# A change to a kernel

A Trainium2 kernel in raw Bass. Each change is traced through the code before it is run; then its result is given, and at the end why.

## The inputs

The reference program's inputs, by name, type and shape:

~~~text
x: float32 [32, 256, 64, 64]
L0_tok_ln_q_w: float32 [256]
L0_tok_ln_q_b: float32 [256]
L0_tok_Wq: float32 [256, 256]
L0_tok_ln_kv_w: float32 [256]
L0_tok_ln_kv_b: float32 [256]
L0_tok_Wkv: float32 [512, 256]
L0_tok_proj_w: float32 [256, 256]
L0_tok_proj_b: float32 [256]
L0_attn_ln_gamma: float32 [256]
L0_attn_ln_beta: float32 [256]
L0_attn_W_qkv: float32 [768, 256]
L0_attn_W_gate: float32 [256, 256]
L0_attn_b_gate: float32 [256]
L0_attn_W_final: float32 [256, 256]
L0_attn_b_final: float32 [256]
L0_ffn_router_w1: float32 [256, 128]
L0_ffn_router_b1: float32 [128]
L0_ffn_router_w2: float32 [128, 6]
L0_ffn_router_b2: float32 [6]
L0_ffn_expert_w1: float32 [6, 256, 256]
L0_ffn_expert_b1: float32 [6, 256]
L0_ffn_expert_w2: float32 [6, 256, 256]
L0_ffn_expert_b2: float32 [6, 256]
L0_ffn_expert_w3: float32 [6, 256, 256]
L0_ffn_expert_b3: float32 [6, 256]
~~~

## The kernel

This version passes the check below. Parts that the changes do not touch are left out, as marked.

~~~python
from contextlib import ExitStack
import concourse.bass as bass
from concourse import mybir
F32 = mybir.dt.float32
ALU = mybir.AluOpType
ACT = mybir.ActivationFunctionType
AX = mybir.AxisListType
P = 128
STRIDE = 4
HEADS = 8
EPS = 1e-5
EXPERTS = 6
# ... lines 13 to 15 left out
def build(nc, x, wq_t, wkv, proj_t, wqkv_t, wgate_t, wfinal_t, vecs, ident_in, masks_in,
          rw1, rb1, rw2, rb2, ew1, eb1, ew2, eb2, ew3, eb3, out):
    NB, C, LOC, N2 = x.shape
    CH = C // P
    PIX = LOC * N2
    LH = LOC // P
    D = C // HEADS
    HPC = P // D
    GROUPS = PIX // P
    LPG = LOC // GROUPS
    QUARTERS = 4
    GPQ = GROUPS // QUARTERS
    PAIRS = GROUPS // 2
    GPH = GROUPS // 2
    LPQ = LOC // QUARTERS
# ... lines 31 to 33 left out
    def at(index, per, n):
        return index * per + n
    def wait(eng, sem, value):
        if not (isinstance(value, int) and value <= 0):
            eng.wait_ge(sem, value)
# ... lines 39 to 49 left out
    def layer_stats(dve, src, n, tmp, mean_var, step, signal):
# ... lines 51 to 54 left out
        dve.tensor_tensor(squares, tmp[:, 0:n, 2], tmp[:, 0:n, 5], ALU.add)
        step(dve.tensor_tensor(diff, tmp[:, 0:n, 1], tmp[:, 0:n, 4], ALU.subtract))
        dve.scalar_tensor_tensor(mean_var[:, :, 0], diff, 0.5, tmp[:, 0:n, 4], ALU.mult, ALU.add)
        step(dve.scalar_tensor_tensor(mean_var[:, :, 1], diff, C / 4.0, diff, ALU.mult, ALU.mult))
        step(dve.tensor_tensor(squares, squares, mean_var[:, :, 1], ALU.add))
        dve.tensor_scalar(mean_var[:, :, 1], squares, 1.0 / C, EPS, ALU.mult, ALU.add).then_inc(signal, 1)
    with ExitStack() as whole:
        def sem(name):
            return whole.enter_context(nc.semaphore(name))
        setup_loads = sem("setup_loads")
        x_loaded = [sem(f"x_loaded{q}") for q in range(QUARTERS)]
# ... lines 66 to 68 left out
        feats_summed = sem("feats_summed")
# ... lines 70 to 80 left out
        agg_made, agg_taken = sem("agg_made"), sem("agg_taken")
        proj_made, h0_ready = sem("proj_made"), sem("h0_ready")
        t_chain, r_chain = sem("tokenizer_vector_steps"), sem("feats_vector_steps")
        h0_var, h0_rstd, h0_twice = sem("h0_var"), sem("h0_rstd"), sem("h0_twice")
# ... lines 85 to 91 stand in the diff
        vs_ready = sem("vs_ready")
        ao_made, ao_taken = sem("ao_made"), sem("ao_taken")
        fin_made, u_var, u_rstd, h1_ready = sem("fin_made"), sem("u_var"), sem("u_rstd"), sem("h1_ready")
        a_chain = sem("attention_vector_steps")
# ... lines 96 to 100 left out
        def halved(bank):
            return banks[bank][:, :].rearrange("p (a b) -> p a b", a=2)
        with ExitStack() as one:
            X = sb(one, "x_image", CH, PIX)
# ... lines 105 to 112 left out
            headmask = sb(one, "head_mask", HPC)
            qscale = sb(one, "head_mask_scaled", HPC)
            vcol = sb(one, "vectors_cols", len(VECS), CH)
            pb_row, vb_row, bf_row = sb(one, "proj_b_row", C), sb(one, "v_bias_row", C), sb(one, "b_final_row", C)
            bq_col, bqm, bk_col, gb_half = sb(one, "bq_col", CH), sb(one, "bq_masked", HEADS), sb(one, "bk_col", CH), sb(one, "gate_b_halved", CH)
            R = sb(one, "feats", CH, LOC)
# ... lines 119 to 124 left out
            PE_, PR = sb(one, "softmax_exp", 2, LPG, N2), sb(one, "attn_scaled", GROUPS, HEADS)
# ... lines 126 to 129 left out
            QM, K = sb(one, "q_masked", HEADS, LOC), sb(one, "k", CH, LOC)
# ... lines 131 to 152 left out
            QP = PIX // QUARTERS
            def halves_of(w):
                return w.rearrange("(c p) n -> p c n", p=P)
            block = one.enter_context(nc.Block())
            @block.sync
# ... lines 158 to 164 stand in the diff
                    wait(sp, h1_ready, at(a, 1, 1))
                    sp.dma_start(h1_img[a], H1[:, :, :]).then_inc(h1_stored, 16)
                setup = [
                    (raw_wq, halves_of(wq_t)), (raw_wk, halves_of(wkv[0:C, :])), (raw_wv, halves_of(wkv[C:2 * C, :])),
                    (raw_wqkv, halves_of(wqkv_t)), (PW[:, :, :], halves_of(proj_t)), (WG[:, :, :], halves_of(wgate_t)),
                    (WF[:, :, :], halves_of(wfinal_t)), (ident[:, :], ident_in),
                    (pixmask[:, :], masks_in[:, 0:SH]), (headmask[:, :], masks_in[:, SH:SH + HPC]),
# ... lines 172 to 174 left out
                for dst, src in setup:
                    sp.dma_start(dst, src).then_inc(setup_loads, 16)
                with nc.allow_non_contiguous_dma(reason="a few hundred values, once"):
                    for v in range(len(VECS)):
                        sp.dma_start(vcol[:, v, :], vecs[v, :].rearrange("(c p) -> p c", p=P),
                                     allow_slow_non_contiguous=True).then_inc(setup_loads, 16)
                for q in range(QUARTERS):
                    load_quarter(0, q)
                for q in range(QUARTERS):
                    load_quarter(1, q)
                for q in range(QUARTERS):
                    load_quarter(2, q)
                store_h1(0)
                with sp.Fori(3, NB) as t:
                    for q in range(QUARTERS):
# ... lines 190 to 193 left out
                sp.wait_ge(h1_stored, 16 * NB)
            SETUP_LOADS = 16 * (14 + len(VECS))
            @block.tensor
            def _(pe):
# ... lines 198 to 214 left out
                pe.wait_ge(su_v, 15)
                for c in range(CH):
                    for m in range(CH):
                        pe.transpose(halved(4)[:, c, m * P:(m + 1) * P], wtmp[:, m, c * P:(c + 1) * P],
# ... lines 219 to 225 stand in the diff
                            last = pe.transpose(halved(2)[:, l, c * P:(c + 1) * P], R[:, c, l * P:(l + 1) * P], ident[:, :])
                    last.then_inc(r_turned, 1)
                def turn_qn(t):
                    wait(pe, qn_ready, at(t, 1, 1))
                    for c in range(CH):
                        for l in range(LH):
                            last = pe.transpose(halved(3)[:, c, l * P:(l + 1) * P], QNT[:, l, c * P:(c + 1) * P], ident[:, :])
                    last.then_inc(qn_turned, 1)
                def make_q(t):
                    wait(pe, qn_taken, at(t, 1, 1))
                    for m in range(CH):
                        for c in range(CH):
                            last = mm(halved(2)[:, m, :], WQ[:, c, m * P:(m + 1) * P], QN[:, c, :],
                                      start=(c == 0), stop=(c == CH - 1))
                    last.then_inc(q_made, 1)
                def make_g(t, steps):
                    for i in steps:
# ... lines 243 to 249 left out
                        for j in range(2):
                            h = 2 * pair + j
                            last = mm(halved(i % 2)[:, j, :], WKm[:, h, c * P:(c + 1) * P], Q[:, h // HPC, :],
                                      start=True, stop=True)
                        last.then_inc(g_made, 1)
                def pixels(c, g):
                    return X[:, c, g * P:(g + 1) * P]
                def turn_pair(t, p):
                    if p % (PAIRS // QUARTERS) == 0:
                        q = p // (PAIRS // QUARTERS)
# ... lines 260 to 265 left out
                    for j in range(2):
                        for c in range(CH):
                            last = pe.transpose(halved(p % 2)[:, j, c * P:(c + 1) * P], pixels(c, 2 * p + j), ident[:, :])
                    last.then_inc(xt_made, 1)
                def score_pair(t, p):
                    ppq = PAIRS // QUARTERS
                    q = p // ppq
                    if p % ppq == 0 and q >= 2:
                        wait(pe, s_taken, at(t, QUARTERS, q - 1))
# ... lines 275 to 281 left out
                def turn_scores(t, u):
                    wait(pe, e_ready, at(t, 2, u + 1))
                    wait(pe, p_taken, at(t, 2, u))
                    pe.transpose(banks[4][:, 0:P], E[:, u * GPH:(u + 1) * GPH, :].rearrange("p g h -> p (g h)"),
                                 ident[:, :]).then_inc(e_turned, 1)
                def turn_probs(t, u):
                    wait(pe, p_ready, at(t, 2, u + 1))
                    pe.transpose(banks[4][:, 0:P], PE_[:, u, :, :].rearrange("p l n -> p (l n)"),
                                 ident[:, :]).then_inc(p_turned, 1)
                def pool_pixels(t, steps):
                    for i in steps:
                        q, c = i // CH, i % CH
                        if c == 0:
                            wait(pe, p_spread, at(t, QUARTERS, q + 1))
                        if i >= 2:
                            wait(pe, (z_taken_act, z_taken_dve)[i % 2], at(t, QUARTERS, i // 2))
                        elif i == 0:
                            wait(pe, xt_taken, at(t, PAIRS, PAIRS))
                        for g in range(q * GPQ, (q + 1) * GPQ):
                            last = mm(banks[i % 2][:, (g % GPQ) * SH:(g % GPQ + 1) * SH], XT[:, g, c * P:(c + 1) * P],
                                      A[:, g, :, :], start=True, stop=True)
                        last.then_inc(z_made, 1)
                def aggregate(t):
                    wait(pe, z_taken_act, at(t, QUARTERS, QUARTERS))
                    wait(pe, z_taken_dve, at(t, QUARTERS, QUARTERS))
                    for m in range(CH):
                        for j in range(HPC):
                            for c in range(CH):
                                last = mm(halved(4)[:, m, :], WVm[:, c, m * HPC + j, :], Z[:, c, m * HPC + j, :],
                                          start=(j == 0 and c == 0), stop=(j == HPC - 1 and c == CH - 1))
                    last.then_inc(agg_made, 1)
                def project(t):
                    wait(pe, agg_taken, at(t, 1, 1))
                    for l in range(LH):
                        for c in range(CH):
                            last = mm(halved(3)[:, l, :], AG[:, c, l * P:(l + 1) * P], PW[:, c, :],
                                      start=(c == 0), stop=(c == CH - 1))
                    last.then_inc(proj_made, 1)
                def turn_tokens(a, src, ready, turned):
                    for c in range(CH):
                        for l in range(LH):
                            last = pe.transpose(halved(5)[:, c, l * P:(l + 1) * P], src[:, l, c * P:(c + 1) * P], ident[:, :])
# ... lines 324 to 332 left out
                def rows_of(bank, w, first, src, made):
                    for m in range(CH):
                        for c in range(CH):
                            last = mm(halved(bank)[:, m, :], w[:, c, first + m * P:first + (m + 1) * P], src[:, c, :],
                                      start=(c == 0), stop=(c == CH - 1))
                    last.then_inc(made, 1)
                def tokens_of(bank, w, first, src, made):
                    for l in range(LH):
                        for c in range(CH):
                            last = mm(halved(bank)[:, l, :], src[:, c, l * P:(l + 1) * P], w[:, c, first:first + C],
                                      start=(c == 0), stop=(c == CH - 1))
                    last.then_inc(made, 1)
                def attn_q(a):
                    wait(pe, n_taken, at(a, 1, 1))
                    rows_of(5, WA, 0, NT, aq_made)
                def attn_k(a):
                    wait(pe, ao_taken, at(a, CH, 0))
                    rows_of(6, WA, C, NT, ak_made)
# ... lines 351 to 357 stand in the diff
                        wait(pe, ak_taken, at(a, CH, CH))
                    elif h == 1:
                        wait(pe, av_taken, at(a, 1, 1))
                    else:
                        wait(pe, as_exped, at(a, HEADS * LH, (h - 1) * LH))
                    for i in range(LH):
                        last = mm(halved(6 + h % 2)[:, i, :], QM[:, h, i * P:(i + 1) * P], K[:, h // HPC, :],
                                  start=True, stop=True)
                    last.then_inc(as_made, 1)
                def attn_out(a, m):
# ... lines 368 to 372 left out
                    for j in range(HPC):
                        for i in range(LH):
                            last = mm(banks[6 + m][:, 0:LOC], VS[:, i, m * HPC + j, :], EX[:, m * HPC + j, i, :],
                                      start=(j == 0 and i == 0), stop=(j == HPC - 1 and i == LH - 1))
# ... lines 377 to 381 left out
                def image(t, a, more=True):
                    T, B = t is not None, a is not None
                    if T: make_g(t, range(0, 4))
                    if B: turn_h0(a)
                    if T: make_g(t, range(4, 6))
                    if B: turn_n(a)
                    if T: make_g(t, range(6, 8))
                    if B: attn_q(a)
                    for p in range(PAIRS):
# ... lines 391 to 398 stand in the diff
                            if p == 2: attn_gate(a)
                            if 3 <= p < 3 + HEADS: attn_scores(a, p - 3)
                    if T: score_pair(t, PAIRS - 1)
# ... lines 402 to 418 stand in the diff
                make_q(0)
                image(0, None)
                image(1, 0)
                with pe.Fori(2, NB - 1) as t:
                    image(t, t - 1)
                image(NB - 1, NB - 2, more=False)
                image(None, NB - 1)
            @block.scalar
            def _(act):
# ... lines 428 to 430 left out
                def take_qn(t):
                    wait(act, qn_turned, at(t, 1, 1))
                    wait(act, q_made, at(t, 1, 0))
                    copy(QN[:, :, :], halved(3)).then_inc(qn_taken, 1)
                def take_q(t):
                    wait(act, q_made, at(t, 1, 1))
                    wait(act, g_made, at(t, HEADS, 0))
                    for m in range(CH):
                        act.activation(Q[:, m, :], halved(2)[:, m, :], ACT.Identity, bias=bq_col[:, m:m + 1],
                                       scale=float(C) ** -0.5).then_inc(q_taken, 1)
                def take_g(t, i):
                    pair, c = i // CH, i % CH
                    wait(act, g_made, at(t, HEADS, i + 1))
                    wait(act, s_made, at(t, QUARTERS, 0))
                    copy(G[:, c, :, 2 * pair:2 * pair + 2].rearrange("p l h -> p h l"),
                         halved(i % 2)).then_inc(g_taken_act, 1)
                def take_xt(t, p):
                    wait(act, xt_made, at(t, PAIRS, p + 1))
                    if p == 0:
                        wait(act, z_made, at(t, 2 * QUARTERS, 0))
                        wait(act, stats_done, at(t, GROUPS, 0))
                    copy(XT[:, 2 * p:2 * p + 2, :], halved(p % 2)).then_inc(xt_taken, 1)
                def exp_scores(t, u):
                    wait(act, e_shifted, at(t, 2, u + 1))
                    act.activation(PE_[:, u, :, :], PE_[:, u, :, :], ACT.Exp).then_inc(e_exped, 1)
                def take_z(t, i):
                    q, c = i // CH, i % CH
                    wait(act, z_made, at(t, 2 * QUARTERS, i + 1))
# ... lines 459 to 461 left out
                def take_agg(t):
                    wait(act, agg_made, at(t, 1, 1))
                    wait(act, proj_made, at(t, 1, 0))
                    copy(AG[:, :, :], halved(4)).then_inc(agg_taken, 1)
                def take_h(a):
                    wait(act, h_turned, at(a, 1, 1))
                    wait(act, gate_made, at(a, 1, 0))
                    copy(HT[:, :, :], halved(5)).then_inc(h_taken, 1)
                def take_n(a):
                    wait(act, n_turned, at(a, 1, 1))
                    wait(act, av_made, at(a, 1, 0))
                    copy(NT[:, :, :], halved(5)).then_inc(n_taken, 1)
# ... lines 474 to 482 stand in the diff
                        act.activation(K[:, m, :], halved(6)[:, m, :], ACT.Identity,
                                       bias=bk_col[:, m:m + 1]).then_inc(ak_taken, 1)
                def take_gate(a):
                    wait(act, gate_made, at(a, 1, 1))
                    wait(act, fin_made, at(a, 1, 0))
                    for m in range(CH):
                        act.activation(GT[:, m, :], halved(5)[:, m, :], ACT.Tanh, bias=gb_half[:, m:m + 1],
                                       scale=0.5).then_inc(gate_taken, 1)
                def exp_attn(a, h):
# ... lines 492 to 495 left out
                    for i in range(LH):
                        act.activation(EX[:, h, i, :], halved(6 + h % 2)[:, i, :], ACT.Exp, bias=nmax[:, h, i:i + 1],
                                       accum_out=esum[:, h, i:i + 1]).then_inc(as_exped, 1)
                def take_gs(t, steps):
                    for i in steps:
                        take_g(t, i)
# ... lines 502 to 504 left out
                def image(t, a, more=True):
                    T, B = t is not None, a is not None
                    if T: take_gs(t, (0, 2))
                    if B: take_h(a)
                    if T: take_gs(t, (4,))
                    if B: take_n(a)
                    if T: take_gs(t, (6,))
                    for p in range(PAIRS):
                        if T: take_xt(t, p)
                        if B:
                            if p == 0: take_attn_q(a)
# ... lines 516 to 529 stand in the diff
                image(1, 0)
                with act.Fori(2, NB - 1) as t:
                    image(t, t - 1)
                image(NB - 1, NB - 2, more=False)
                image(None, NB - 1)
            T_LINKS, A_LINKS = 20, 7
            @block.vector
            def _(dve):
# ... lines 538 to 543 left out
                dve.tensor_tensor(wtmp, raw_wv, row_b.unsqueeze(1).to_broadcast([P, CH, C]), ALU.mult).then_inc(su_v, 1)
                dve.wait_ge(su_v, 5)
                dve.tensor_reduce(bv_col[:, :, 0], wtmp, AX.X, ALU.add).then_inc(su_v, 1)
                dve.wait_ge(su_v, 6)
                for c in range(CH):
                    dve.tensor_scalar(bv_wide[:, c, :], ones, bv_col[:, c, :], None, ALU.mult).then_inc(su_v, 1)
                dve.tensor_tensor(beta_wide, vcol[:, BETA, :].unsqueeze(2).to_broadcast([P, CH, P]),
                                  ones.unsqueeze(1).to_broadcast([P, CH, P]), ALU.mult).then_inc(su_v, 1)
                n = 9
                for raw in (raw_wk, raw_wv):
                    if raw is raw_wv:
                        dve.wait_ge(su_v, n)
                    dve.tensor_tensor(wtmp if raw is raw_wv else raw_wk, raw,
                                      row_w.unsqueeze(1).to_broadcast([P, CH, C]), ALU.mult).then_inc(su_v, 1)
# ... lines 558 to 560 left out
                    dve.tensor_reduce(wmean[:, :, 0], dst, AX.X, ALU.add).then_inc(su_v, 1)
                    n += 1
                    dve.wait_ge(su_v, n)
                    dve.scalar_tensor_tensor(dst, wmean.to_broadcast([P, CH, C]), -1.0 / C, dst,
                                             ALU.mult, ALU.add).then_inc(su_v, 1)
# ... lines 566 to 568 left out
                for h in range(HEADS):
                    dve.tensor_scalar(WKm[:, h, :], raw_wk[:, h // HPC, :], headmask[:, h % HPC:h % HPC + 1], None,
                                      ALU.mult).then_inc(su_v, 1)
                dve.tensor_scalar(qscale[:, :], headmask[:, :], float(D) ** -0.5, None, ALU.mult).then_inc(su_v, 1)
                dve.tensor_scalar(gb_half[:, :], vcol[:, BGATE, :], 0.5, None, ALU.mult).then_inc(su_v, 1)
                dve.tensor_scalar(WF[:, :, :], WF[:, :, :], 0.5, None, ALU.mult).then_inc(su_v, 1)
                for c in range(CH):
                    dve.tensor_scalar(WQ[:, c, :], raw_wq[:, c, :], vcol[:, QW, c:c + 1], None, ALU.mult).then_inc(su_v, 1)
                    dve.tensor_scalar(WA[:, c, :], raw_wqkv[:, c, :], vcol[:, GAMMA, c:c + 1], None, ALU.mult).then_inc(su_v, 1)
                SU_P = 2 * CH + 4 * CH + 2 * CH + CH * CH
                dve.wait_ge(su_p, SU_P)
                dve.tensor_scalar(bq_col[:, :], banks[0][:, 0:CH], float(C) ** -0.5, None, ALU.mult).then_inc(su_v, 1)
                dve.tensor_copy(bk_col[:, :], banks[1][:, CH:2 * CH]).then_inc(su_v, 1)
                dve.tensor_copy(vb_row[:, :], banks[2][:, 0:C]).then_inc(su_v, 1)
                dve.tensor_tensor(pb_row[:, :], banks[3][:, 0:C], pb_raw, ALU.add).then_inc(su_v, 1)
                n += HEADS + 3 + 2 * CH + 4
                dve.wait_ge(su_v, n)
                for m in range(CH):
                    dve.tensor_scalar(bqm[:, m * HPC:(m + 1) * HPC], qscale[:, :], banks[1][:, m:m + 1], None,
                                      ALU.mult).then_inc(su_v, 1)
                for m in range(CH):
                    for j in range(HPC):
                        h = m * HPC + j
                        dve.tensor_copy(WVm[:, :, h, j * D:(j + 1) * D], halved(4)[:, :, h * D:(h + 1) * D]).then_inc(su_v, 1)
                n += CH + HEADS
                dve.wait_ge(su_v, n)
# ... lines 595 to 605 stand in the diff
                    wait(dve, r_turned, at(t, 1, 1))
                    wait(dve, rb_ready, at(t, 1, 0))
                    dve.tensor_scalar(RT[:, :, :], halved(2), 1.0 / N2, None, ALU.mult).then_inc(r_taken, 1)
                    dve.wait_ge(r_taken, at(t, 1, 1))
                    rstep.start(t)
                    stats(RT, LH, mv, rstep, r_var)
                    rstep.finish()
                def norm_q(t):
                    wait(dve, r_rstd, at(t, 1, 1))
                    for l in range(LH):
                        ins = dve.tensor_scalar(QNT[:, l, :], RT[:, l, :], mv[:, l, 0:1], rstd2[:, l:l + 1],
                                                ALU.subtract, ALU.mult)
                    ins.then_inc(qn_ready, 1)
                def take_g(t, i):
                    pair, c = i // CH, i % CH
                    wait(dve, g_made, at(t, HEADS, i + 1))
                    dve.tensor_copy(G[:, c, :, 2 * pair:2 * pair + 2].rearrange("p l h -> p h l"),
                                    halved(i % 2)).then_inc(g_taken_dve, 1)
# ... lines 624 to 627 left out
                def take_scores(t, q):
                    wait(dve, s_made, at(t, QUARTERS, q + 1))
                    dve.tensor_tensor(SM[:, :, :], banks[2 + q % 2][:, :].rearrange("p (g s) -> p g s", g=GPQ),
                                      pixmask[:, :].unsqueeze(1).to_broadcast([P, GPQ, SH]), ALU.mult).then_inc(s_taken, 1)
                    dve.wait_ge(s_taken, at(t, QUARTERS, q + 1))
                    tstep(dve.tensor_reduce(E[:, q * GPQ:(q + 1) * GPQ, :],
                                            SM[:, :, :].rearrange("p g (l h) -> p g h l", h=HEADS), AX.X, ALU.add))
                def pixel_var(t, u):
                    half = slice(u * GPH, (u + 1) * GPH)
                    wait(dve, stats_done, at(t, GROUPS, (u + 1) * GPH))
                    diff, sq = vt[:, 0, half], vt[:, 1, half]
                    dve.tensor_tensor(sq, st[:, half, 2], st[:, half, 5], ALU.add)
                    tstep(dve.tensor_tensor(diff, st[:, half, 1], st[:, half, 4], ALU.subtract))
                    tstep(dve.scalar_tensor_tensor(diff, diff, C / 4.0, diff, ALU.mult, ALU.mult))
                    tstep(dve.tensor_tensor(sq, sq, diff, ALU.add))
                    dve.tensor_scalar(diff, sq, 1.0 / C, EPS, ALU.mult, ALU.add).then_inc(pix_var, 1)
                def by_head(u):
                    return RS[:, u * GPH:(u + 1) * GPH].unsqueeze(2).to_broadcast([P, GPH, HEADS])
                def scale_scores(t, u):
                    wait(dve, pix_rstd, at(t, 2, u + 1))
                    half = E[:, u * GPH:(u + 1) * GPH, :]
                    dve.tensor_tensor(half, half, by_head(u), ALU.mult).then_inc(e_ready, 1)
                def over_pixels(ap):
                    return ap.unsqueeze(2).to_broadcast([P, LPG, N2])
                def softmax_shift(t, u):
                    wait(dve, e_turned, at(t, 2, u + 1))
                    src = banks[4][:, 0:P].rearrange("p (l n) -> p l n", n=N2)
                    tstep(dve.tensor_reduce(mx[:, u, :], src, AX.X, ALU.max))
                    dve.tensor_tensor(PE_[:, u, :, :], src, over_pixels(mx[:, u, :]), ALU.subtract).then_inc(e_shifted, 1)
                def softmax_divide(t, u):
                    wait(dve, e_exped, at(t, 2, u + 1))
                    tstep(dve.tensor_reduce(den[:, u, :], PE_[:, u, :, :], AX.X, ALU.add))
                    tstep(dve.reciprocal(den[:, u, :], den[:, u, :]))
                    dve.tensor_tensor(PE_[:, u, :, :], PE_[:, u, :, :], over_pixels(den[:, u, :]), ALU.mult).then_inc(p_ready, 1)
                def take_probs(t, u):
                    wait(dve, p_turned, at(t, 2, u + 1))
                    wait(dve, p_spread, at(t, QUARTERS, 2 * u + 2 - QUARTERS))
                    dve.tensor_tensor(PR[:, u * GPH:(u + 1) * GPH, :], banks[4][:, 0:P].rearrange("p (g h) -> p g h", h=HEADS),
                                      by_head(u), ALU.mult).then_inc(p_taken, 1)
                def take_z(t, i):
                    q, c = i // CH, i % CH
                    wait(dve, z_made, at(t, 2 * QUARTERS, i + 1))
                    dve.tensor_copy(Z[:, c, :, q * GPQ * LPG:(q + 1) * GPQ * LPG],
                                    banks[i % 2][:, :].rearrange("p (l h) -> p h l", h=HEADS)).then_inc(z_taken_dve, 1)
                def take_h0(t):
# ... lines 673 to 675 left out
                    dve.tensor_tensor(H0[:, :, :], halved(3), RTB[:, :, :], ALU.add).then_inc(h0_ready, 1)
                    dve.wait_ge(h0_ready, at(t, 1, 1))
                def norm_h0(a, t):
                    wait(dve, h0_rstd, at(a, 1, 1))
                    if t is not None:
                        wait(dve, qn_turned, at(t, 1, 1))
                    for l in range(LH):
# ... lines 683 to 688 stand in the diff
                                      vb_row[:, :].unsqueeze(1).to_broadcast([P, LH, C]), ALU.add).then_inc(av_taken, 1)
                def max_attn(a, h):
                    wait(dve, as_made, at(a, HEADS, h + 1))
                    dve.tensor_reduce(nmax[:, h, :], halved(6 + h % 2), AX.X, ALU.max, negate=True).then_inc(as_max, 1)
                def scale_v(a, m):
                    heads = slice(m * HPC, (m + 1) * HPC)
                    wait(dve, as_exped, at(a, HEADS * LH, (m + 1) * HPC * LH))
                    astep(dve.reciprocal(esum[:, heads, :], esum[:, heads, :]))
                    for j in range(HPC):
                        h = m * HPC + j
                        ins = dve.tensor_tensor(VS[:, :, h, j * D:(j + 1) * D], V[:, :, h, :],
                                                esum[:, h, :].unsqueeze(2).to_broadcast([P, LH, D]), ALU.mult)
                    ins.then_inc(vs_ready, 1)
                def gate_out(a, m):
# ... lines 703 to 705 left out
                    dve.scalar_tensor_tensor(O[:, m, :], GT[:, m, :], 1.0, banks[6 + m][:, 0:LOC],
                                             ALU.add, ALU.mult).then_inc(ao_taken, 1)
                def add_attn(a):
                    wait(dve, fin_made, at(a, 1, 1))
                    wait(dve, h0_twice, at(a, 1, 1))
                    astep(dve.tensor_tensor(U[:, :, :], halved(5), H2[:, :, :], ALU.add))
                    stats(U, LH, bmv, astep, u_var)
                def norm_u(a):
                    wait(dve, u_rstd, at(a, 1, 1))
                    wait(dve, h1_stored, at(a, 16, 0))
                    for l in range(LH):
                        ins = dve.tensor_scalar(H1[:, l, :], U[:, l, :], bmv[:, l, 0:1], brstd[:, l:l + 1],
                                                ALU.subtract, ALU.mult)
                    ins.then_inc(h1_ready, 1)
                def image(t, a, more=True):
# ... lines 721 to 730 stand in the diff
                        if B:
                            if p == 2: take_v(a)
                            if p == 9: scale_v(a, 0)
# ... lines 734 to 773 stand in the diff
                image(1, 0)
                with dve.Fori(2, NB - 1) as t:
                    image(t, t - 1)
                image(NB - 1, NB - 2, more=False)
                image(None, NB - 1)
            @block.gpsimd
            def _(pool):
# ... lines 781 to 784 left out
                def feats_rstd(t):
                    wait(pool, r_var, at(t, 1, 1))
                    root(rstd2[:, :], mv[:, :, 1], r_rstd)
                def feats_bias(t):
                    wait(pool, h0_ready, at(t, 1, 0))
                    pool.tensor_tensor(RTB[:, :, :], RT[:, :, :], pb_row[:, :].unsqueeze(1).to_broadcast([P, LH, C]),
                                       ALU.add).then_inc(rb_ready, 1)
# ... lines 792 to 795 left out
                def spread(t, q):
                    if q % 2 == 0:
                        wait(pool, p_taken, at(t, 2, q // 2 + 1))
                        wait(pool, z_made, at(t, 2 * QUARTERS, 2 * (q + 2) - 2 * QUARTERS))
                    g = slice(q * GPQ, (q + 1) * GPQ)
                    pool.tensor_tensor(A[:, g, :, :], PR[:, g, :].unsqueeze(2).to_broadcast([P, GPQ, LPG, HEADS]),
                                       pixmask[:, :].rearrange("p (l h) -> p l h", h=HEADS).unsqueeze(1).to_broadcast(
                                           [P, GPQ, LPG, HEADS]), ALU.mult).then_inc(p_spread, 1)
                def h0_parts(t):
# ... lines 805 to 808 left out
                    for l in range(LH):
                        tstep(pool.tensor_tensor(H2[:, l, :], H0[:, l, :], H0[:, l, :], ALU.add))
                    for l in range(LH):
                        ins = pool.tensor_tensor(H2[:, l, :], H2[:, l, :], bf_row[:, :], ALU.add)
# ... lines 813 to 819 left out
                def image(t, a, more=True):
                    T, B = t is not None, a is not None
                    if T:
                        tstep.start(t)
                        feats_bias(t)
                        pixel_rstd(t, 0)
                        spread(t, 0)
                        spread(t, 1)
# ... lines 828 to 836 stand in the diff
                image(0, None)
                image(1, 0)
                with pool.Fori(2, NB - 1) as t:
                    image(t, t - 1)
                image(NB - 1, NB - 2, more=False)
# ... lines 842 to 856 left out
        with ExitStack() as two:
# ... lines 858 to 879 left out
            def _(sp):
                def load_tokens(i, slot):
                    wait(sp, f_var, at(i, 1, -1))
                    sp.dma_start(HTOK[:, slot, :, :], tok_view[i]).then_inc(tok_loaded[slot], 16)
                sp.wait_ge(h1_stored, 16 * NB)
                load_tokens(0, 0)
                for e in range(E6):
                    for W, w in ((W1, ew1), (W2, ew2), (W3, ew3)):
                        sp.dma_start(W[:, e, :, :], w[e].rearrange("(c p) n -> p c n", p=P)).then_inc(w_loads, 16)
                load_tokens(1, 1)
                with nc.allow_non_contiguous_dma(reason="biases, once"):
                    for dst, src in ((B1[:, :, 0], eb1[:, 0:P].rearrange("e p -> p e")), (B1[:, :, 1], eb1[:, P:C].rearrange("e p -> p e")),
                                     (B2[:, :, 0], eb2[:, 0:P].rearrange("e p -> p e")), (B2[:, :, 1], eb2[:, P:C].rearrange("e p -> p e")),
                                     (RB1[:, :], rb1.rearrange("(p o) -> p o", o=1))):
                        sp.dma_start(dst, src, allow_slow_non_contiguous=True).then_inc(w_loads, 16)
                sp.dma_start(RB2[:, :], rb2.partition_broadcast(P)).then_inc(w_loads, 16)
                sp.dma_start(B3[:, :], eb3).then_inc(w_loads, 16)
                sp.dma_start(RW1[:, :, :], rw1.rearrange("(c p) n -> p c n", p=P)).then_inc(w_loads, 16)
                sp.dma_start(RW2[:, :], rw2).then_inc(w_loads, 16)
                sp.dma_start(before[:, :, :], masks_in[:, SH + HPC:SH + HPC + E6 * E6].rearrange(
                    "p (a b) -> p a b", a=E6)).then_inc(w_loads, 16)
                def store(i):
                    wait(sp, f_ready, at(i, 1, 1))
                    sp.dma_start(out_view[i], OUT[:, :, :]).then_inc(out_stored, 16)
                with sp.Fori(1, CHUNKS // 2) as j:
# ... lines 905 to 909 left out
                sp.wait_ge(out_stored, 16 * CHUNKS)
            @block.tensor
            def _(pe):
# ... lines 913 to 942 left out
                def chunk(i, half, slot):
                    router(i, half, slot)
                    for s in range(STAGES):
# ... lines 946 to 954 left out
                        if s == 2:
# ... lines 956 to 958 left out
                            for k in range(TT):
                                last = mm(halved(4 + k // 2)[:, k % 2, :], WTT[:, k, :], B3[:, :], start=True, stop=True)
                            last.then_inc(b3_made, 1)
                        if s >= 2:
# ... lines 963 to 965 left out
                            for k in range(TT):
                                for c in range(CH):
                                    last = mm(halved(4 + k // 2)[:, k % 2, :], A2[:, c, k * P:(k + 1) * P], W3[:, e, c, :],
# ... lines 969 to 976 left out
            def _(act):
# ... lines 978 to 981 left out
                def chunk(i):
# ... lines 983 to 989 left out
                    act.activation(RH[:, :], banks[7][:, :], ACT.Relu, bias=RB1[:, 0:1]).then_inc(rh_taken, 1)
                    for e in range(E6):
                        for m in range(CH):
# ... lines 993 to 995 left out
                            act.activation(A1[:, m, :], banks[m][:, :], ACT.Relu, bias=B1[:, e, m:m + 1]).then_inc(l1_taken, 1)
# ... lines 997 to 1002 left out
            def _(dve):
# ... lines 1004 to 1007 left out
                def softmax_logits(i):
                    dve.wait_ge(logits_made, at(i, 1, 1))
                    step(dve.tensor_tensor(LG[:, :, :], banks[7][:, 0:TT * E6].rearrange("p (k e) -> p k e", e=E6),
                                           RB2[:, :].unsqueeze(1).to_broadcast([P, TT, E6]), ALU.add))
# ... lines 1012 to 1029 left out
                def weigh(i):
# ... lines 1031 to 1035 left out
                    dve.tensor_tensor(PX[:, :, :], PX[:, :, :], six(l_den[:, :]), ALU.mult).then_inc(wt_ready, 1)
                def take_l2(i, e):
                    for m in range(CH):
# ... lines 1039 to 1041 left out
                        dve.tensor_scalar(A2[:, m, :], banks[2 + m][:, :], B2[:, e, m:m + 1], 0.0,
                                          ALU.add, ALU.max).then_inc(l2_taken, 1)
# ... lines 1044 to 1116 left out
    before = np.broadcast_to((np.arange(EXPERTS)[None, :] < np.arange(EXPERTS)[:, None]).ravel(), (P, EXPERTS ** 2))
# ... lines 1118 to 1133 left out
~~~

## The check

Each version is built for the chip and then run in the instruction-level simulator with its race detector on. The run must end, and the outputs must be finite and agree with the reference within bounds. A version can fail by a data race, a semaphore race, a deadlock, NaN or inf, wrong values, a read of memory that it has not written, or a refusal by the build. The simulator fills memory that was never written with NaN and refuses most reads of bytes that still belong to an earlier tile. The race detector takes semaphore waits and drains, with what follows from them, as order. Queue order serves between TensorE's matmuls and transposes, except in the row-tile case below; on another engine it does not order a compute instruction's write after an earlier compute instruction's read, whatever the distance. It also counts as data races, when nothing orders them, two engines on one PSUM bank and 32-partition quadrant, reads included; two matmuls from different row tiles of one tiling mode into one bank and quadrant; and two Pool instructions in which different Q7 cores both read or both write the same 16 partitions, the cores being counted from each operand's start partition. A wait on an engine's compute instruction covers its earlier compute instructions. Most reads of SBUF or PSUM bytes last written under another tensor's name are refused, padding included.

## Change 1, to the kernel above

~~~diff
--- before.py
+++ after.py
@@ -85,7 +85,8 @@
         pool_t_chain = sem("tokenizer_pool_steps")
         h_turned, h_taken = sem("h_turned"), sem("h_taken")
         n_ready, n_turned, n_taken = sem("n_ready"), sem("n_turned"), sem("n_taken")
-        aq_made, aq_taken, ak_made, ak_taken = sem("aq_made"), sem("aq_taken"), sem("ak_made"), sem("ak_taken")
+        aq_made, aq_taken_act, aq_taken_dve = sem("aq_made"), sem("aq_taken_act"), sem("aq_taken_dve")
+        ak_made, ak_taken = sem("ak_made"), sem("ak_taken")
         av_made, av_taken = sem("av_made"), sem("av_taken")
         gate_made, gate_taken = sem("gate_made"), sem("gate_taken")
         as_made, as_max, as_exped = sem("as_made"), sem("as_max"), sem("as_exped")
@@ -158,7 +159,7 @@
             def _(sp):
                 def load_quarter(t, q):
                     wait(sp, s_made, at(t, QUARTERS, q + 1 - QUARTERS))
-                    wait(sp, feats_summed, at(t, QUARTERS, q + 1 - QUARTERS))
+                    wait(sp, feats_summed, at(t, QUARTERS * CH, (q + 1 - QUARTERS) * CH))
                     sp.dma_start(X[:, :, q * QP:(q + 1) * QP],
                                  x_img[t, :, :, q * QP:(q + 1) * QP]).then_inc(x_loaded[q], 16)
                 def store_h1(a):
@@ -219,7 +220,7 @@
                                      ident[:, :]).then_inc(su_p, 1)
                 pe.wait_ge(setup_done, 1)
                 def turn_feats(t):
-                    wait(pe, feats_summed, at(t, QUARTERS, QUARTERS))
+                    wait(pe, feats_summed, at(t, QUARTERS * CH, QUARTERS * CH))
                     wait(pe, s_taken, at(t, QUARTERS, 0))
                     for l in range(LH):
                         for c in range(CH):
@@ -351,7 +352,8 @@
                 def attn_v(a):
                     tokens_of(7, WA, 2 * C, NT, av_made)
                 def attn_gate(a):
-                    wait(pe, aq_taken, at(a, HEADS, HEADS))
+                    wait(pe, aq_taken_act, at(a, HPC, HPC))
+                    wait(pe, aq_taken_dve, at(a, HPC, HPC))
                     rows_of(5, WG, 0, HT, gate_made)
                 def attn_scores(a, h):
                     if h == 0:
@@ -391,8 +393,8 @@
                         if T:
                             turn_pair(t, p)
                             if p: score_pair(t, p - 1)
-                            if p == 11: turn_scores(t, 0)
-                            if p == 14: turn_probs(t, 0)
+                            if p == 12: turn_scores(t, 0)
+                            if p == 15: turn_probs(t, 0)
                         if B:
                             if p == 0: attn_k(a)
                             if p == 1: attn_v(a)
@@ -402,17 +404,19 @@
                     if B: attn_out(a, 0)
                     if T:
                         turn_scores(t, 1)
-                        pool_pixels(t, range(0, 4))
+                        pool_pixels(t, range(0, 3))
                         turn_probs(t, 1)
+                        pool_pixels(t, range(3, 4))
                     if B: attn_out(a, 1)
-                    if T: pool_pixels(t, range(4, 8))
+                    if T:
+                        if more: turn_feats(t + 1)
+                        pool_pixels(t, range(4, 7))
+                        if more: turn_qn(t + 1)
+                        pool_pixels(t, range(7, 8))
                     if B: attn_final(a)
                     if T:
-                        if more: turn_feats(t + 1)
                         aggregate(t)
-                        if more:
-                            turn_qn(t + 1)
-                            make_q(t + 1)
+                        if more: make_q(t + 1)
                         project(t)
                 turn_feats(0)
                 turn_qn(0)
@@ -474,9 +478,9 @@
                 def take_attn_q(a):
                     wait(act, aq_made, at(a, 1, 1))
                     wait(act, as_made, at(a, HEADS, 0))
-                    for h in range(HEADS):
-                        act.activation(QM[:, h, :], halved(5)[:, h // HPC, :], ACT.Identity, bias=bqm[:, h:h + 1],
-                                       scale=qscale[:, h % HPC:h % HPC + 1]).then_inc(aq_taken, 1)
+                    for h in range(HPC):
+                        act.activation(QM[:, h, :], halved(5)[:, 0, :], ACT.Identity, bias=bqm[:, h:h + 1],
+                                       scale=qscale[:, h:h + 1]).then_inc(aq_taken_act, 1)
                 def take_attn_k(a):
                     wait(act, ak_made, at(a, 1, 1))
                     for m in range(CH):
@@ -516,14 +520,13 @@
                             if p == 1: take_attn_k(a)
                             if p == 3: take_gate(a)
                             if 4 <= p < 4 + HEADS: exp_attn(a, p - 4)
-                        if T and p == 12: exp_scores(t, 0)
+                        if T and p == 13: exp_scores(t, 0)
                     if T:
                         exp_scores(t, 1)
                         take_zs(t, (0, 2, 4, 6))
+                        if more: take_qn(t + 1)
                         take_agg(t)
-                        if more:
-                            take_qn(t + 1)
-                            take_q(t + 1)
+                        if more: take_q(t + 1)
                 take_qn(0)
                 take_q(0)
                 image(0, None)
@@ -595,11 +598,11 @@
                 dve.nop().then_inc(setup_done, 1)
                 tstep, astep = Steps(dve, t_chain, T_LINKS), Steps(dve, a_chain, A_LINKS)
                 rstep = Steps(dve, r_chain, 4)
-                def sum_feats(t, q):
+                def sum_feats(t, q, c):
                     wait(dve, x_loaded[q], at(t, 16, 16))
                     wait(dve, r_turned, at(t, 1, 0))
-                    dve.tensor_reduce(R[:, :, q * LPQ:(q + 1) * LPQ], X[:, :, q * QP:(q + 1) * QP].rearrange(
-                        "p c (l n) -> p c l n", n=N2), AX.X, ALU.add).then_inc(feats_summed, 1)
+                    dve.tensor_reduce(R[:, c, q * LPQ:(q + 1) * LPQ], X[:, c, q * QP:(q + 1) * QP].rearrange(
+                        "p (l n) -> p l n", n=N2), AX.X, ALU.add).then_inc(feats_summed, 1)
                 def stats(src, n, mean_var, step, signal):
                     layer_stats(dve, src, n, bnt, mean_var, step, signal)
                 def take_r(t):
@@ -683,6 +686,12 @@
                         ins = dve.tensor_scalar(NH[:, l, :], H0[:, l, :], amv[:, l, 0:1], arstd[:, l:l + 1],
                                                 ALU.subtract, ALU.mult)
                     ins.then_inc(n_ready, 1)
+                def take_attn_q(a):
+                    wait(dve, aq_made, at(a, 1, 1))
+                    wait(dve, as_made, at(a, HEADS, 0))
+                    for h in range(HPC, HEADS):
+                        dve.tensor_scalar(QM[:, h, :], halved(5)[:, 1, :], qscale[:, h % HPC:h % HPC + 1], bqm[:, h:h + 1],
+                                          ALU.mult, ALU.add).then_inc(aq_taken_dve, 1)
                 def take_v(a):
                     wait(dve, av_made, at(a, 1, 1))
                     dve.tensor_tensor(V[:, :, :, :].rearrange("p l h d -> p l (h d)"), halved(7),
@@ -721,10 +730,12 @@
                     T, B = t is not None, a is not None
                     if T: tstep.start(t)
                     if B: astep.start(a)
+                    if T: take_g(t, 1)
                     if B: norm_h0(a, t)
                     if T:
-                        for i in range(1, HEADS, 2):
+                        for i in range(3, HEADS, 2):
                             take_g(t, i)
+                    if B: take_attn_q(a)
                     for p in range(PAIRS):
                         if B and 4 <= p < 4 + HEADS: max_attn(a, p - 4)
                         if T: pixel_stats(t, p)
@@ -734,40 +745,46 @@
                             if p == 14: scale_v(a, 1)
                         if T:
                             if p in (5, 9, 13): take_scores(t, (p - 5) // 4)
-                            if p == 9: pixel_var(t, 0)
-                            if p == 10: scale_scores(t, 0)
-                            if p == 12: softmax_shift(t, 0)
-                            if p == 13: softmax_divide(t, 0)
-                            if p == 15: take_probs(t, 0)
-                            if more and p in (8, 11): sum_feats(t + 1, (p - 8) // 3)
+                            if p == 10: pixel_var(t, 0)
+                            if p == 11: scale_scores(t, 0)
+                            if p == 13: softmax_shift(t, 0)
+                            if p == 14: softmax_divide(t, 0)
+                            if more and p in (12, 15): sum_feats(t + 1, 0, (p - 12) // 3)
                     if T:
+                        take_probs(t, 0)
                         pixel_var(t, 1)
                         take_scores(t, QUARTERS - 1)
                         scale_scores(t, 1)
+                        if more: sum_feats(t + 1, 1, 0)
                         softmax_shift(t, 1)
+                        if more: sum_feats(t + 1, 1, 1)
                         take_z(t, 1)
                         softmax_divide(t, 1)
+                        if more: sum_feats(t + 1, 2, 0)
+                        take_probs(t, 1)
                         take_z(t, 3)
-                        take_probs(t, 1)
                     if B: gate_out(a, 0)
-                    if T and more: sum_feats(t + 1, 2)
+                    if T and more:
+                        sum_feats(t + 1, 2, 1)
+                        sum_feats(t + 1, 3, 0)
+                        sum_feats(t + 1, 3, 1)
                     if B: gate_out(a, 1)
                     if T:
+                        if more: take_r(t + 1)
                         take_z(t, 5)
+                        if more: norm_q(t + 1)
                         take_z(t, 7)
-                        if more: sum_feats(t + 1, 3)
-                    if B: add_attn(a)
-                    if T and more:
-                        take_r(t + 1)
-                        norm_q(t + 1)
-                    if B: norm_u(a)
+                    if B:
+                        add_attn(a)
+                        norm_u(a)
                     if T:
                         take_h0(t)
                         stats(H0, LH, amv, tstep, h0_var)
                         tstep.finish()
                     if B: astep.finish()
                 for q in range(QUARTERS):
-                    sum_feats(0, q)
+                    for c in range(CH):
+                        sum_feats(0, q, c)
                 take_r(0)
                 norm_q(0)
                 image(0, None)
@@ -828,9 +845,9 @@
                         pixel_rstd(t, 1)
                         spread(t, 2)
                         spread(t, 3)
+                        if more: feats_rstd(t + 1)
                     if B: u_root(a)
                     if T:
-                        if more: feats_rstd(t + 1)
                         h0_parts(t)
                         tstep.finish()
                 feats_rstd(0)
~~~

### Trace

1. The hunks in order.
- Semaphores: `aq_taken` splits into `aq_taken_act` and `aq_taken_dve`.
- `load_quarter` and `turn_feats`: the `feats_summed` counts are scaled by `CH`.
- `attn_gate`: waits on both new semaphores before writing bank 5.
- PE `image`: `turn_scores(t, 0)` and `turn_probs(t, 0)` (bank 4) move one pair later; `turn_feats(t + 1)` (bank 2) and `turn_qn(t + 1)` (bank 3) move up among the `pool_pixels` steps (banks 0, 1).
- ACT `take_attn_q`: heads 0 to `HPC - 1` only, reading `halved(5)[:, 0, :]`.
- ACT `image`: `exp_scores(t, 0)` at p 13; `take_qn(t + 1)` before `take_agg`.
- DVE `sum_feats`: one reduce per quarter and chunk, into `R`.
- New DVE `take_attn_q`: heads `HPC` to `HEADS - 1`, reads `halved(5)[:, 1, :]`, writes `QM`.
- DVE `image`: reordered; the new call sits before the pair loop.
- Pool `image`: `feats_rstd(t + 1)` moves before `u_root(a)`.

2. Sizes. `halved` cuts a 512-column bank into two halves of 256, indexed by `c` in `range(CH)` and filled `P` columns per `l`, so CH = 2, C = 256, LOC = 256, LH = 2. Then D = 32 and HPC = 4. The passing code tests `p == 15`, and `turn_scores` turns `GPH * HEADS` = 128 columns, so GPH = 16, GROUPS = 32, PAIRS = 16, four pairs to a quarter.

3. `feats_summed` counts. DVE issues per image (0,0) at p 12, (0,1) at p 15, then (1,0), (1,1), (2,0), (2,1), (3,0), (3,1): eight increments in quarter order. `turn_feats(t)` waits for 8t + 8, the whole image. `load_quarter(t, q)` waits for 8t + 2(q + 1 − 4) = 8(t − 1) + 2(q + 1): both chunks of quarter q of image t − 1. For t = 0 the values are −6, −4, −2, 0 and `wait` skips them; for t = 1, q = 0 it is 2; for t = 2, q = 3 it is 16. One engine increments, so each value has one meaning. The counts agree.

4. New operands of DVE `take_attn_q`. One PSUM tensor input, an SBUF output, two fp32 pointer scalars `qscale[:, h % HPC]` and `bqm[:, h]`. Both are written in DVE's own setup, closed by `dve.wait_ge(su_v, n)`. The arithmetic `in * qscale + bqm` equals ACT's `scale * in + bias`. Heads 4 to 7 have `h // HPC` = 1, the half read; on ACT `h % HPC` equals `h` for 0 to 3. The overwrite of `QM` waits on `as_made` at 8a, all score matmuls of the image before. `attn_gate` waits for 4a + 4 on each semaphore, four increments per engine per image, and it precedes `attn_scores` on PE, so `QM` is complete before it is read. Values and counts hold.

5. Do the two readers of bank 5 have an order? PE: `rows_of(5, WA, 0, NT, aq_made)` writes both halves, all 128 partitions, and increments `aq_made` once. The first trip with attention is `image(1, 0)`, a = 0.
- ACT `take_attn_q(0)`: `wait(act, aq_made, at(a, 1, 1))` is value 1; the `as_made` wait is 0 and skipped. Four activations then read columns 0 to 255 of bank 5.
- DVE `take_attn_q(0)`: the same two waits, value 1 and skipped. Four `tensor_scalar` read columns 256 to 511 of bank 5.
Both halves are one 2 KiB bank, and both reads cover all four quadrants. The Trainium skill, "PSUM — Partial Sum Buffer", states that a ScalarE read and a VectorE read on one bank and quadrant collide even at disjoint columns. The check counts the same pair as a data race, so only a semaphore chain between the two groups would clear it.

6. Is there a chain from DVE's reads to ACT's? ACT calls `take_attn_q(a)` at p == 0, right after `take_xt(t, 0)`. That waits on `xt_made` at 16t + 1, `z_made` at 8t, and `stats_done` at 32t. `stats_done` at 32 belongs to DVE's work in image 0, long before the new reads. `xt_made` comes from `turn_pair(1, 0)`, issued on PE right after `attn_q`. The waits of `turn_pair` (lines 260 to 265) are left out. The only increments on the new DVE reads are `aq_taken_dve`, and the DVE instruction behind them is `pixel_stats(1, 0)`, whose body is left out and which follows `take_xt` filling `XT` (`take_xt` guards that buffer with `stats_done`). The only printed wait on `aq_taken_dve` is in `attn_gate` at p == 2 on PE, after `turn_pair(1, 0)` has been issued. No printed line puts ACT behind DVE.

7. Is there a chain from ACT's reads to DVE's? Before its reads DVE waits on `g_made` for steps 1, 3, 5, 7, on `h0_rstd`, `qn_turned` and `aq_made`. All the PE increments come from instructions at or before `attn_q`, and ACT's reads come after `aq_made`, so none of them can carry ACT's reads. `aq_taken_act` is waited on only in `attn_gate`. Neither direction is ordered; the pair is a bank conflict in `image(1, 0)`, on every schedule the detector sees.

8. Anything earlier, in `image(0, None)`? Bank 2: `turn_feats(1)` waits `s_taken` at 4, after DVE's last read of banks 2 and 3, and on `feats_summed` at 16. `make_q(1)` rewrites bank 2 after `qn_taken`, which follows `qn_ready`, which follows `take_r(1)` reading it. Bank 3: `turn_qn(1)` follows `s_taken`; `project(0)` waits `agg_taken` at 1, and ACT now runs `take_qn(1)` before `take_agg(0)`, so that wait covers the bank 3 read. `RT`: `take_r(1)` waits `rb_ready` at 1 from `feats_bias(0)`. Bank 4: `turn_scores(0, 1)` waits `p_taken` at 1; `turn_probs` waits `p_ready`, behind `softmax_shift`. These close.

9. Deadlock in the tail? DVE `take_z(t, 1)` needs `z_made` step 1, given by `pool_pixels(range(0, 3))`; step 2 needs ACT's `take_z(0)`, behind `exp_scores(t, 1)`, which needs only `softmax_shift(t, 1)`, issued before `take_z(t, 1)`. `turn_probs(t, 1)` needs `softmax_divide(t, 1)`, next on DVE. Step 3 needs one `z_taken_dve`. `turn_feats(t + 1)` needs the last `sum_feats`, issued before `gate_out(a, 1)` and `take_r`. Step 4 needs `spread(t, 2)`, behind `take_probs(t, 1)`. `norm_q` needs `feats_rstd(t + 1)`, now ahead of `u_root`, which would otherwise block on `add_attn`. `turn_qn` precedes step 7, and `norm_q` precedes `take_z(t, 7)`. ACT `take_qn` follows `take_z(6)`, made before `turn_qn`. No cycle appears in the printed waits.

10. Weighing. The counts, operands and tail order hold as far as printed. The one fault found is ACT and DVE reading the two halves of PSUM bank 5 after the same `aq_made` value with no chain either way, first in `image(1, 0)`. Unseen waits on `x_loaded` and `XT` could add something, but nothing printed comes earlier. The forecast is a data race of the PSUM bank kind.

Verdict before the run: it fails with a data race (chance of passing: 4 in 100).

### Result

The version failed with a data race.

~~~text
PsumBankConflict: PSUM bank conflict (core 0): Activation READ(bank5) and the earlier DVE READ(bank5) both use PSUM bank 5, partitions 0-31, and nothing orders them: the earlier instruction is DVE instruction #173 and engine Activation is only synchronized with DVE instructions through #169.
Prior Instruction I-2650 : DVE TensorScalarPtr out=[dt.float32@q_masked_set+1792:[[2048, 128], [1, 256]]] in=[dt.float32@bank5_set+256:[[512, 128], [1, 256]], dt.float32@head_mask_scaled_set+3:[[4, 128], [1, 1]], dt.float32@bq_masked_set+7:[[8, 128], [1, 1]]] op0=AluOpType.mult reverse0=False op1=AluOpType.add reverse1=False apply_transpose=False is_tensor_scalar_addr=False is_scalar_tensor_tensor=False is_tensor_tensor_scan=False negate_second_output=False  update:S[aq_taken_dve]++1
Current Instruction I-1900 : ACT Activation wait:S[aq_made]>=1 out=[dt.float32@q_masked_set:[[2048, 128], [1, 256]]] in=[dt.float32@bank5_set:[[512, 128], [1, 256]], dt.float32@bq_masked_set:[[8, 128], [1, 1]], dt.float32@head_mask_scaled_set:[[4, 128], [1, 1]], 0] func=ActivationFunctionType.Identity  update:S[aq_taken_act]++1
~~~

## Trying a fix

Steps 5 to 7 found it: I-2650, DVE instruction #173, is head 7's read of bank 5; I-1900 is ACT's head 0 read, after waits reaching DVE only through #169. ACT must wait for all four `aq_taken_dve` increments; DVE reaches its reads earlier in `image`.

~~~diff
--- before.py
+++ after.py
@@ -478,4 +478,5 @@
                 def take_attn_q(a):
                     wait(act, aq_made, at(a, 1, 1))
+                    wait(act, aq_taken_dve, at(a, HPC, HPC))
                     wait(act, as_made, at(a, HEADS, 0))
                     for h in range(HPC):
~~~

The wait for 4a + 4 puts ACT's four reads after DVE's four. No cycle appears: DVE's reads need `aq_made`, and the earlier `g_made` steps need only ACT copies issued before `take_attn_q`. PE still waits for both counts before rewriting bank 5. The other reordered bank accesses are ordered by printed waits. The risk is a second fault in the moved tail, hidden by this one or resting on a left-out wait; a pass is the likelier outcome. Chance of passing: 87 in 100.

The patched version passed the check.

The pass confirms that ACT's wait on `aq_taken_dve` cures the fault with no deadlock under the check; the patched version was not run on a chip. The split stays; only the overlap of the two read groups is given up. "are ordered by printed waits" claims too much: the waits of `make_g` and `take_h0` are left out, so the forecast guessed there. No other printed place needs the same mending.

## Why change 1 failed

The rule comes from the check and from the Trainium skill, "PSUM — Partial Sum Buffer": two engines must not use one bank and quadrant at once, reads at disjoint columns included. Before the change ACT alone made these reads, so no two engines read the bank here. A chip would be harmed whenever the two reads overlap in time: that page reports a collision error and wrong data for colliding readers (not run).

The trace in hindsight. Step 5 decided it by seeing that "Both halves are one 2 KiB bank"; steps 6 and 7 rightly showed no chain either way. Step 6 rested on the left-out waits of `turn_pair` and the left-out body of `pixel_stats`; the message settles that doubt. Step 9 rested on the left-out `u_root` for "would otherwise block on `add_attn`". The patched version keeps the new `feats_summed` counts and the reordered tail, which bears out steps 3, 8 and 9 in the simulator.

To carry over. When a change splits the evacuation of a matmul result between ScalarE and VectorE, check whether the two parts lie in the same PSUM bank and quadrant. If they do, a shared wait on the producer is not enough: one reader must be ordered behind the other by a semaphore or a chain of them, or one engine must do all the reads, or the parts must be moved to different banks or quadrants.
